# A change to a kernel

A Trainium2 kernel in raw Bass. Each change is traced through the code before it is run; then its result is given, and at the end why.

## The inputs

From the reference program:

~~~python
kernel_name = 'mk_conv_attn_hybrid_d2_conv_nhwc256_f9d7fa'
~~~

The reference program's inputs, by name, type and shape:

~~~text
x: float32 [4, 56, 56, 256]
L0_conv_Wq: float32 [256, 32]
L0_conv_bq: float32 [32]
L0_conv_Wk: float32 [256, 32]
L0_conv_bk: float32 [32]
L0_conv_Wv: float32 [256, 256]
L0_conv_bv: float32 [256]
L0_conv_rpb: float32 [8, 13, 13]
L0_conv_Wp: float32 [256, 256]
L0_conv_bp: float32 [256]
L1_attn_w_qkv: float32 [256, 768]
L1_attn_b_qkv: float32 [768]
L1_attn_w_out: float32 [256, 256]
L1_attn_b_out: float32 [256]
L1_ffn_gate_w: float32 [256, 8]
L1_ffn_gate_b: float32 [8]
L1_ffn_w1: float32 [8, 256, 1024]
L1_ffn_b1: float32 [8, 1024]
L1_ffn_w2: float32 [8, 1024, 256]
L1_ffn_b2: float32 [8, 256]
~~~

## The kernel

This version passes the check below. Parts that the changes do not touch are left out, as marked.

~~~python
from contextlib import ExitStack
import numpy as np
import concourse.bass as bass
from concourse import mybir
F32 = mybir.dt.float32
F32R = mybir.dt.float32r
U32 = mybir.dt.uint32
U8 = mybir.dt.uint8
ALU = mybir.AluOpType
ACT = mybir.ActivationFunctionType
AX_X = mybir.AxisListType.X
B, H, W, C = 4, 56, 56, 256
N = H * W
T = B * N
TT = 112
NT = N // TT
GW = 4 * TT
NG = N // GW
CC = C // 128
NH, HD, LR = 8, 32, 4
K7 = 7
RPB = 2 * K7 - 1
SUB = W // K7
HT = N // NH
TR = HT // H
QT = 29
# ... lines 27 to 31 left out
KT = (N + 127) // 128
KTAIL = N - 128 * (KT - 1)
# ... lines 34 to 39 left out
class Count:
    def __init__(self, eng, sem, base):
        self.eng, self.sem, self.base, self.n = eng, sem, base, 0
    def after(self, instruction):
        self.n += 1
        instruction.then_inc(self.sem, 1)
        self.eng.wait_ge(self.sem, self.base + self.n)
def inverse_root(dve, ch, out, variance, eps, spread, rooted, n):
    dve.tensor_scalar(out, variance, eps, None, ALU.add).then_inc(spread, 1)
    dve.wait_ge(rooted, n)
    ch.after(dve.reciprocal(out, out))
def root(act, out, spread, rooted, n):
    act.wait_ge(spread, n)
    act.activation(out, out, ACT.Sqrt).then_inc(rooted, 1)
def layer0_project(nc, A, S):
    with ExitStack() as ctx:
        def sb(name, shape, dt=F32):
            return ctx.enter_context(nc.sbuf_tensor("p0_" + name, shape, dt))
        def sem(name):
            return ctx.enter_context(nc.semaphore("p0_" + name))
        idn = sb("idn", [TT, TT])
# ... lines 61 to 63 left out
        bqk = sb("bqk", [64, 1])
        sqk = sb("sqk", [64, 1])
        bvb = sb("bvb", [TT, C])
        xs = sb("xs", [TT, NT, C])
        xT = sb("xT", [128, CC, N])
        stats = sb("stats", [128, CC, NG, 6])
        mv = sb("mv", [128, CC, 2])
# ... lines 71 to 73 left out
        rstd = sb("rstd", [128, CC])
        tmp = sb("tmp", [64, 2, GW])
        qkh = sb("qkh", [64, N], F32R)
        qkl = sb("qkl", [64, N], F32R)
        vs = sb("vs", [TT, NT, C])
        idle = sb("idle", [128, 2])
# ... lines 80 to 82 left out
        PS = ctx.enter_context(nc.psum_tensor("p0_ps", [128, 8, 512], F32))
        consts, loaded, turned, copied = sem("consts"), sem("loaded"), sem("turned"), sem("copied")
        stat, grouped, normed, chain = sem("stat"), sem("grouped"), sem("normed"), sem("chain")
        qk_made, qk_read, qk_split = sem("qk_made"), sem("qk_read"), sem("qk_split")
        v_made, v_read, stored, image_done = sem("v_made"), sem("v_read"), sem("stored"), sem("image_done")
        spread, rooted = sem("spread"), sem("rooted")
        rpb_loaded, filled, negated = sem("rpb_loaded"), sem("far_filled"), sem("rpb_negated")
        tables_filled, placed, tiled = sem("tables_filled"), sem("rows_placed"), sem("tiles_placed")
        CHAIN = 5 + NG
        block = ctx.enter_context(nc.Block())
# ... lines 93 to 178 left out
        def _(act):
            with act.Fori(0, B) as b:
                for k in range(CC * NG):
                    g, c = divmod(k, CC)
                    act.wait_ge(turned, b * (CC * NG) + k + 1)
                    act.activation(xT[:, c, GW * g:GW * g + GW], PS[:, k % 4, 0:GW], ACT.Copy).then_inc(copied, 1)
                root(act, rstd[:, :], spread, rooted, b + 1)
                act.wait_ge(image_done, b + 1)
# ... lines 187 to 228 left out
def layer0_attend(nc, A, S):
    with ExitStack() as ctx:
        def sb(name, shape, dt=F32):
            return ctx.enter_context(nc.sbuf_tensor("n0_" + name, shape, dt))
        def sem(name):
            return ctx.enter_context(nc.semaphore("n0_" + name))
        PAD = TR
        KW = 8 * W
        U = 4 * QT
        NLOAD = 16 * (16 + 16 + SUB)
        INVERT, NORM, TURN, COPY, MIX, READ = 2, 3, 4, 5, 9, 14
        NSM, NP, NPT = 4, 6, 12
        BS, BT, BO = 0, 3, 6
        idn = sb("idn", [TT, TT])
        bias = sb("bias", [TT, 4, 5, KW])
# ... lines 244 to 249 left out
        vt = sb("vt", [TT, 4 * NT, HD])
# ... lines 251 to 256 left out
        yT = sb("yT", [128, N])
        PS = ctx.enter_context(nc.psum_tensor("n0_ps", [128, 8, 512], F32))
        consts, zeroed, bias_done = sem("consts"), sem("zeroed"), sem("bias_done")
        bias_loaded = [sem("bias_loaded0"), sem("bias_loaded1")]
        loaded, queries_placed, keys_placed = sem("loaded"), sem("queries_placed"), sem("keys_placed")
        values_placed, scored, maxed = sem("values_placed"), sem("scored"), sem("maxed")
        exped, inverted, normed, turned = sem("exped"), sem("inverted"), sem("normed"), sem("turned")
        copied, mixed, out_read, stored = sem("copied"), sem("mixed"), sem("out_read"), sem("stored")
        steps = sem("steps")
        kv = [first_key_row(r) for r in range(QT)]
        block = ctx.enter_context(nc.Block())
        @block.sync
        def _(sp):
            def load(g, b, it):
# ... lines 271 to 274 left out
                for hh in range(4):
                    tok = g * (4 * HT) + hh * HT
                    for term in range(4):
                        rows = slice(32 * hh + 4 * term, 32 * hh + 4 * term + 4)
# ... lines 279 to 284 left out
                for s in range(SUB):
                    src = S["v0"][b, g * (4 * HT):(g + 1) * (4 * HT), HD * s:HD * s + HD]
# ... lines 287 to 313 left out
        def _(pe):
            pe.wait_ge(consts, 16)
            with pe.Fori(0, 2 * B) as it:
                pe.wait_ge(keys_placed, it + 1)
                pe.wait_ge(queries_placed, it + 1)
                for n in range(4 * QT + MIX):
                    if n < U:
# ... lines 321 to 323 left out
                        rows = slice(32 * hh, 32 * hh + 16)
# ... lines 325 to 354 left out
        def _(dve):
            def read_out(it, r):
# ... lines 357 to 359 left out
                t0, t1 = (7, 14) if r == 0 else (0, 7) if r == QT - 1 else (0, 14)
# ... lines 361 to 366 left out
            with dve.Fori(0, 2) as g:
# ... lines 368 to 373 left out
                dve.sem_inc(steps, 1)
                with dve.Fori(0, B) as b:
                    it = g * B + b
                    dve.wait_ge(loaded, (it + 1) * NLOAD)
                    dve.tensor_copy(qp[:, :].rearrange("p (r s t) -> p r s t", r=QT, s=SUB),
                                    qn[:, :, :].rearrange("p s (r t) -> p r s t", r=QT)).then_inc(queries_placed, 1)
                    for n in range(4 * (QT - 1) + READ + 1):
                        if n < U:
# ... lines 382 to 385 left out
                            dve.sem_inc(steps, 1)
# ... lines 387 to 390 left out
                        if NORM <= n < U + NORM:
                            m = n - NORM
                            dve.wait_ge(inverted, it * U + m + 1)
                            dve.tensor_scalar(P[:, m % NP, :], P[:, m % NP, :], rc[:, m % 8:m % 8 + 1], None,
                                              ALU.mult).then_inc(normed, 1)
                        if INVERT <= n < U + INVERT:
                            m = n - INVERT
                            dve.wait_ge(exped, it * U + m + 1)
                            dve.reciprocal(rc[:, m % 8:m % 8 + 1], rs[:, m % 8:m % 8 + 1]).then_inc(inverted, 1)
                        if n >= READ and (n - READ) % 4 == 0:
                            read_out(it, (n - READ) // 4)
        @block.scalar
        def _(act):
            with act.Fori(0, 2 * B) as it:
                act.wait_ge(loaded, (it + 1) * NLOAD)
                act.activation(vt[:, :, :], vn[:, :, :], ACT.Copy).then_inc(values_placed, 1)
                for n in range(U + COPY):
                    if n < U:
                        act.wait_ge(maxed, it * U + n + 1)
                        if n >= NP:
                            act.wait_ge(turned, it * U + n - NP + 1)
                        act.activation(P[:, n % NP, :], sm[:, n % NSM, :], ACT.Exp, bias=mx[:, n % 8:n % 8 + 1],
                                       scale=-1.0, accum_out=rs[:, n % 8:n % 8 + 1]).then_inc(exped, 1)
                    if n >= COPY:
                        m = n - COPY
                        act.wait_ge(turned, it * U + m + 1)
                        if m >= NPT and m % 4 == 0:
                            act.wait_ge(mixed, it * QT + (m - NPT) // 4 + 1)
                        act.activation(PTs[:, m % NPT, :], PS[0:TT, BT + m % 3, 0:KW], ACT.Copy).then_inc(copied, 1)
                act.wait_ge(mixed, (it + 1) * QT)
        @block.gpsimd
        def _(pool):
            with pool.Fori(0, 2 * B) as it:
                pool.wait_ge(loaded, (it + 1) * NLOAD)
                pool.sem_inc(steps, 1)
                pool.tensor_copy(kp[:, :, :], kn[:, :, :]).then_inc(keys_placed, 1)
                pool.wait_ge(scored, (it + 1) * U)
def layer0_output(nc, A, S):
    with ExitStack() as ctx:
        def sb(name, shape, dt=F32):
            return ctx.enter_context(nc.sbuf_tensor("o0_" + name, shape, dt))
# ... lines 432 to 597 stand in the diff
            return ctx.enter_context(nc.sbuf_tensor("a1_" + name, shape, dt))
        def sem(name):
            return ctx.enter_context(nc.semaphore("a1_" + name))
        QUADS = 2 * B
        STEPS = NG * KT
        MX = 4 * KT * NG
        HMX = KT * NG
        PAIRS = KT // 2
        SUMS = PAIRS + 1
        HS = 4 * STEPS
        LAG = 5
        RING, MAXES = 5, 3
        HEAD_STEPS = 42
        idn = sb("idn", [128, 128])
        ones = sb("ones", [128, HD])
        qp = sb("qp", [98, 4, N], F32R)
        kp = sb("kp", [98, 4, N], F32R)
        hq = sb("hq", [96, N], F32R)
        hk = sb("hk", [96, N], F32R)
        vt = sb("vt", [128, KT, 128])
# ... lines 618 to 622 left out
        P = sb("P", [128, 2 * RING, 2, GW])
        added2 = sb("added2", [128, 6, 2, GW])
        sums = sb("sums", [128, GW])
        y = sb("y", [128, 2, GW])
        yo = sb("yo", [128, 2, GW])
        PS = ctx.enter_context(nc.psum_tensor("a1_ps", [128, 8, 512], F32))
        MAX, MIX, SUM = 3, 6, 7
        consts, cleared, loaded, head_loaded = sem("consts"), sem("cleared"), sem("loaded"), sem("head_loaded")
        keyed, topped, chain, top_turned = sem("keyed"), sem("topped"), sem("chain"), sem("top_turned")
        neg_stored, neg_loaded = sem("neg_stored"), sem("neg_loaded")
        scored, exped, added, mixed, summed = sem("scored"), sem("exped"), sem("added"), sem("mixed"), sem("summed")
# ... lines 634 to 636 left out
        steps = sem("steps")
        CHAIN = 5
        KGROUPS = [(5 * u, min(5 * u + 5, KT)) for u in range(KT // 5)]
        LOADS = 3 * NG + 3 * len(KGROUPS) + len(KGROUPS) + 1
        def rows_of(t):
            return 128 if t < KT - 1 else KTAIL
# ... lines 643 to 652 left out
        block = ctx.enter_context(nc.Block())
        @block.sync
        def _(sp):
            def load_q(m, j):
                for term in range(3):
                    sp.dma_start(qp[32 * term:32 * term + 32, :, GW * j:GW * j + GW].bitcast(F32),
                                 S["q1"][(0, 0, 1)[term], m].rearrange("(h d) n -> d h n", d=HD)
                                 [:, :, GW * j:GW * j + GW]).then_inc(loaded, 16)
            def load_kv(m, u):
                t0, t1 = KGROUPS[u]
                c0, c1 = 128 * t0, min(128 * t1, N)
                for term in range(3):
                    sp.dma_start(kp[32 * term:32 * term + 32, :, c0:c1].bitcast(F32),
# ... lines 666 to 674 stand in the diff
                sp.dma_start(S["neg"][1], negl[:, :].bitcast(F32)).then_inc(neg_stored, 16)
                sp.wait_ge(neg_stored, (m + 1) * 32)
                sp.dma_start(qp[96:98, :, :].bitcast(F32),
                             S["neg"].rearrange("u (h t) p -> u h (t p)", h=4)[:, :, 0:N]).then_inc(neg_loaded, 16)
            def store_y(q, j):
                sp.wait_ge(divided, q * NG + j + 1)
                sp.dma_start(S["y1T"][q, :, GW * j:GW * j + GW], yo[:, j % 2, :]).then_inc(stored[j % 2], 16)
            def quad(q, more):
                m = q + 1
                for n in range(STEPS + 1):
                    if more and n in (1, HEAD_STEPS, 2 * HEAD_STEPS, 3 * HEAD_STEPS):
                        hh = n // HEAD_STEPS
                        sp.wait_ge(keyed, m * MX + HMX * hh)
                        for term in range(3):
                            rows = slice(32 * term, 32 * term + 32)
                            head = slice(HD * hh, HD * hh + HD)
                            sp.dma_start(hq[rows, :].bitcast(F32), S["q1"][(0, 0, 1)[term], m, head, :])\
                              .then_inc(head_loaded, 16)
                            sp.dma_start(hk[rows, :].bitcast(F32), S["k1"][(0, 1, 0)[term], m, head, :])\
# ... lines 694 to 705 left out
            sp.dma_start(idn[:, :], A["eye"]).then_inc(consts, 16)
# ... lines 707 to 717 left out
        def _(pe):
            def product_for_maximum(m, i, q_of, k_of):
# ... lines 720 to 724 left out
                pe.matmul(PS[0:rows_of(t), MAX + i % MAXES, 0:GW], q_of(hh)[:, 128 * t:128 * t + rows_of(t)],
                          k_of(hh)[:, GW * k:GW * k + GW], start=True, stop=True).then_inc(keyed, 1)
            def turn_maxima(m):
                pe.wait_ge(chain, m * CHAIN + 2)
                pe.transpose(PS[0:4 * KT, MAX + 1, 0:128], top[:, :], idn[:, :]).then_inc(top_turned, 1)
            def mix(q, n):
                j, t = divmod(n, KT)
                rows = rows_of(t)
# ... lines 733 to 735 left out
                if rows < 128:
                    pe.sem_inc(steps, 1)
# ... lines 738 to 741 left out
                if t == KT - 1:
# ... lines 743 to 745 left out
                    last.then_inc(summed, 1)
# ... lines 747 to 802 left out
        def _(dve):
# ... lines 804 to 862 left out
        def _(act):
# ... lines 864 to 873 left out
            def quad(q):
                for n in range(STEPS):
                    t = n % KT
                    for hh in range(4):
                        pair = hh // 2
                        if n >= RING and hh % 2 == 0:
                            j0, t0 = divmod(n - RING, KT)
# ... lines 881 to 901 left out
        def _(pool):
            with pool.Fori(0, QUADS) as q:
                for j in range(NG):
                    for u in range(PAIRS):
                        for pair in range(2):
                            n = KT * j + 2 * u
                            a = 2 * (PAIRS * j + u) + pair
                            if pair == 0 and a >= 6:
                                before = PAIRS * j + u - 3
                                pool.wait_ge(summed, q * (SUMS * NG) + sum_number(before // PAIRS, before % PAIRS))
                            pool.wait_ge(exped, q * HS + 4 * (n + 1) + 2 * pair + 2)
                            pool.tensor_tensor(added2[:, a % 6, :, :], P[:, (2 * n + pair) % (2 * RING), :, :],
                                               P[:, (2 * n + 2 + pair) % (2 * RING), :, :], ALU.add).then_inc(added, 1)
                pool.wait_ge(summed, (q + 1) * (SUMS * NG))
def layer1_output(nc, A, S):
    with ExitStack() as ctx:
        def sb(name, shape, dt=F32):
            return ctx.enter_context(nc.sbuf_tensor("o1_" + name, shape, dt))
        def sem(name):
            return ctx.enter_context(nc.semaphore("o1_" + name))
        idn = sb("idn", [TT, TT])
# ... lines 923 to 926 left out
        yT = sb("yT", [128, CC, N])
        ts = sb("ts", [TT, NT, C])
        xn = sb("xn", [TT, 4, C])
        xT = sb("xT", [128, CC, N])
        stats = sb("stats", [TT, NT, 6])
        mv = sb("mv", [TT, NT, 2])
        rstd = sb("rstd", [TT, NT])
        lg = sb("lg", [TT, NT, EXP])
        zero = sb("zero", [1, C])
        idle = sb("idle", [TT, 2])
        spread, rooted = sem("spread"), sem("rooted")
        PS = ctx.enter_context(nc.psum_tensor("o1_ps", [128, 8, 512], F32))
        consts, loaded, made, summed, normed = sem("consts"), sem("loaded"), sem("made"), sem("summed"), sem("normed")
        turned, copied, chain, gated, gate_read = sem("turned"), sem("copied"), sem("chain"), sem("gated"), sem("gate_read")
        zeroed, zero_stored, stored, image_done = sem("zeroed"), sem("zero_stored"), sem("stored"), sem("image_done")
        CHAIN = 4
        block = ctx.enter_context(nc.Block())
# ... lines 944 to 996 left out
        def _(act):
            with act.Fori(0, B) as b:
                root(act, rstd[:, :], spread, rooted, b + 1)
                for k in range(CC * NG):
                    g, c = divmod(k, CC)
                    act.wait_ge(turned, b * (CC * NG) + k + 1)
                    act.activation(xT[:, c, GW * g:GW * g + GW], PS[:, 4 + k % 4, 0:GW], ACT.Copy).then_inc(copied, 1)
                act.wait_ge(image_done, b + 1)
# ... lines 1005 to 1038 left out
def route(nc, A, S):
    with ExitStack() as ctx:
        def sb(name, shape, dt=F32):
            return ctx.enter_context(nc.sbuf_tensor("r_" + name, shape, dt))
        def sem(name):
            return ctx.enter_context(nc.semaphore("r_" + name))
        J = B * NT
# ... lines 1046 to 1061 left out
        before = sb("before", [TT, EXP, J])
        zeros = sb("zeros", [TT, J])
        token = sb("token", [TT, J])
        rows = sb("rows", [TT, J, 2])
        empty = sb("empty", [112, SLOTS // 112, 2])
        PS = ctx.enter_context(nc.psum_tensor("r_ps", [128, 4, 512], F32))
        loaded, chain, told, counted, shifted = sem("loaded"), sem("chain"), sem("told"), sem("counted"), sem("shifted")
        exped, table_cleared, scattered = sem("exped"), sem("table_cleared"), sem("scattered")
        emptied, placed = sem("emptied"), sem("placed")
        block = ctx.enter_context(nc.Block())
# ... lines 1072 to 1076 left out
        def _(sp):
            for dst, src in ((lg[:, :, :], S["logits"]), (back[:, :], A["back"]), (first[:, :], A["first"]),
                             (upper[:, :], A["upper"]), (token[:, :], A["token"])):
                sp.dma_start(dst, src).then_inc(loaded, 16)
            sp.wait_ge(emptied, 2)
            sp.dma_start(S["table"].rearrange("(p a) b -> p a b", p=112), empty[:, :, :]).then_inc(table_cleared, 16)
            sp.wait_ge(table_cleared, 16)
        @block.gpsimd
        def _(pool):
            pool.memset(empty[:, :, 0], float(T)).then_inc(emptied, 1)
            pool.memset(empty[:, :, 1], 0.0).then_inc(emptied, 1)
            pool.wait_ge(table_cleared, 16)
            pool.wait_ge(placed, 1)
            for j in range(J):
                pool.indirect_dma_start(out=S["table"], out_offset=bass.IndirectOffsetOnAxis(ap=slotu[:, j:j + 1], axis=0),
                                        in_=rows[:, j, :], in_offset=None, bounds_check=SLOTS - 1,
                                        oob_is_err=False).then_inc(scattered, 16)
            pool.wait_ge(scattered, 16 * J)
        @block.scalar
        def _(act):
            act.wait_ge(shifted, 1)
            act.activation(e2[:, :, :], e2[:, :, :], ACT.Exp).then_inc(exped, 1)
        @block.tensor
        def _(pe):
            pe.wait_ge(told, 1)
            for half in range(2):
                cols = hot[:, :, :].rearrange("p j e -> p (j e)")[:, half * HALF:half * HALF + HALF]
                pe.matmul(PS[0:TT, half, 0:HALF], upper[:, :], cols, start=True, stop=True).then_inc(counted, 1)
                pe.matmul(PS[0:TT, 2 + half, 0:HALF], ones[:, :], cols, start=True, stop=True).then_inc(counted, 1)
# ... lines 1106 to 1147 left out
def experts(nc, A, S):
    with ExitStack() as ctx:
        def sb(name, shape, dt=F32):
            return ctx.enter_context(nc.sbuf_tensor("e_" + name, shape, dt))
        def sem(name):
            return ctx.enter_context(nc.semaphore("e_" + name))
        FB = FF // 128
        ST = (CAP + 127) // 128
        STAIL = CAP - 128 * (ST - 1)
        SG = (ST + 3) // 4
        idn = sb("idn", [128, 128])
# ... lines 1159 to 1165 left out
        xn = sb("xn", [128, 4, C])
        stats = sb("stats", [128, ST, 6])
        mv = sb("mv", [128, ST, 2])
        rstd = sb("rstd", [128, ST])
        xT = sb("xT", [128, 2, CC, 512])
# ... lines 1171 to 1176 left out
        idle = sb("idle", [128, 2])
        spread, rooted = sem("spread"), sem("rooted")
        PS = ctx.enter_context(nc.psum_tensor("e_ps", [128, 8, 512], F32))
        consts, cleared, told, gathered = sem("consts"), sem("cleared"), sem("told"), sem("gathered")
        loaded = [sem("loaded0"), sem("loaded1")]
        chain, normed, turned, copied = sem("chain"), sem("normed"), sem("turned"), sem("copied")
        hidden, relued, made, finished = sem("hidden"), sem("relued"), sem("made"), sem("finished")
# ... lines 1184 to 1186 left out
        steps = sem("steps")
        CHAIN = 3 * SG + 4 * ST
# ... lines 1189 to 1192 left out
        block = ctx.enter_context(nc.Block())
# ... lines 1194 to 1200 left out
        def _(sp):
            def load(e, p):
                sp.dma_start(tab[:, p, 0:ST - 1, :],
                             S["table"][bass.ds(e * CAP, 128 * (ST - 1)), :].rearrange("(t p) b -> p t b", p=128))\
                  .then_inc(loaded[p], 16)
                sp.dma_start(tab[0:STAIL, p, ST - 1, :], S["table"][bass.ds(e * CAP + 128 * (ST - 1), STAIL), :])\
                  .then_inc(loaded[p], 16)
                sp.dma_start(w1[:, p, :, :], A["w1"][e].rearrange("(c p) n -> p c n", p=128)).then_inc(loaded[p], 16)
                sp.dma_start(w2[:, p, :, :], A["w2"][e].rearrange("(c p) n -> p c n", p=128)).then_inc(loaded[p], 16)
                sp.dma_start(b1[:, p, :], A["b1"][e].rearrange("(c p) -> p c", p=128),
                             allow_slow_non_contiguous=True).then_inc(loaded[p], 16)
                sp.dma_start(b2b[:, p, :], A["b2"][bass.ds(e, 1), :].to_broadcast([128, C])).then_inc(loaded[p], 16)
# ... lines 1213 to 1229 left out
        def _(pool):
# ... lines 1231 to 1251 left out
        def _(pe):
            def turn(e, g):
                tiles = range(4 * g, min(4 * g + 4, ST))
                pe.wait_ge(normed, e * ST + tiles[-1] + 1)
                for c in range(CC):
                    if g >= 1:
                        pe.wait_ge(copied, e * (CC * SG) + (g - 1) * CC + c + 1)
                    for t in tiles:
                        last = pe.transpose(PS[:, c, 128 * (t % 4):128 * (t % 4) + size(t)],
                                            xn[0:size(t), t % 4, 128 * c:128 * c + 128],
                                            idn[0:size(t), 0:size(t)])
                    last.then_inc(turned, 1)
# ... lines 1264 to 1291 left out
        def _(act):
            def expert(i, p, more):
                e = 2 * i + p
                act.wait_ge(loaded[p], (i + 1) * 96)
                for g in range(SG):
                    root(act, rstd[:, 4 * g:min(4 * g + 4, ST)], spread, rooted, e * SG + g + 1)
                    for c in range(CC):
                        act.wait_ge(turned, e * (CC * SG) + g * CC + c + 1)
                        act.activation(xT[:, g % 2, c, 0:width(g)], PS[:, c, 0:width(g)], ACT.Copy).then_inc(copied, 1)
                    if g >= 1:
                        act.wait_ge(made, e * ST + 4 * g)
                    for f in range(FB):
                        n = g * FB + f
                        act.wait_ge(hidden, e * (SG * FB) + n + 1)
                        act.activation(hT[:, f, 0:width(g)], PS[:, 2 + n % 3, 0:width(g)], ACT.Relu,
                                       bias=b1[:, p, f:f + 1]).then_inc(relued, 1)
                act.wait_ge(made, (e + 1) * ST)
            for_experts(act, expert)
        @block.vector
        def _(dve):
# ... lines 1312 to 1314 left out
            dve.memset(tab[:, :, ST - 1, :], float(T)).then_inc(cleared, 1)
            dve.sem_inc(read, 2)
            def tell(i, p):
                dve.wait_ge(loaded[p], (i + 1) * 96)
                dve.tensor_copy(tok[:, p, :], tab[:, p, :, 0]).then_inc(told, 1)
            def expert(i, p, more):
                e = 2 * i + p
                ch = Count(dve, chain, e * CHAIN)
                def finish(t):
                    s = size(t)
                    y_, f_, n_, o_ = (v[0:s, t % 2, :] for v in (y, fin, nan, yf))
                    dve.wait_ge(made, e * ST + t + 1)
                    dve.tensor_tensor(y_, PS[0:s, 5 + t % 2, 0:C], b2b[0:s, p, :], ALU.add).then_inc(read, 1)
# ... lines 1328 to 1340 left out
                    dve.tensor_tensor(o_, o_, xg[0:s, p, t, :], ALU.add).then_inc(finished, 1)
                for g in range(SG):
                    tiles = range(4 * g, min(4 * g + 4, ST))
                    for t in tiles:
# ... lines 1345 to 1347 left out
                        last = dve.bn_stats(stats[0:s, t, :], xg[0:s, p, t, :])
                    ch.after(last)
                    dve.tensor_copy(idle[:, 1:2], idle[:, 0:1])
                    for t in tiles:
                        last = dve.bn_aggr(mv[0:size(t), t, :], stats[0:size(t), t, :])
                    ch.after(last)
                    inverse_root(dve, ch, rstd[:, 4 * g:tiles[-1] + 1], mv[:, 4 * g:tiles[-1] + 1, 1], 1e-5,
                                 spread, rooted, e * SG + g + 1)
                    for t in tiles:
                        s = size(t)
                        if g >= 1:
                            dve.wait_ge(turned, e * (CC * SG) + g * CC)
                        dve.tensor_scalar(xn[0:s, t % 4, :], xg[0:s, p, t, :], mv[0:s, t, 0:1], rstd[0:s, t:t + 1],
                                          ALU.subtract, ALU.mult).then_inc(normed, 1)
# ... lines 1362 to 1364 left out
                        for t in range(4 * g - 4, 4 * g):
                            finish(t)
                for t in range(4 * SG - 4, ST):
                    finish(t)
                assert ch.n == CHAIN, ch.n
            tell(0, 0)
            for_experts(dve, expert)
STAGES = (layer0_project, layer0_attend, layer0_output, layer1_attend, layer1_output, route, experts)
SCRATCH = {
    "toeplitz": [W, NH * RPB, W],
    "bias": [NH, 5, TT, 8 * W],
    "qk0": [B, 2, 64, N],
    "v0": [B, N, C],
    "y0T": [2 * B, 128, N],
# ... lines 1379 to 1385 stand in the diff
    "logits": [TT, B * NT, EXP],
    "table": [SLOTS, 2],
}
INPUTS = {
    "x": "x", "L0_conv_Wq": "Wq0", "L0_conv_bq": "bq0", "L0_conv_Wk": "Wk0", "L0_conv_bk": "bk0",
    "L0_conv_Wv": "Wv0", "L0_conv_bv": "bv0", "L0_conv_rpb": "rpb", "L0_conv_Wp": "Wp0", "L0_conv_bp": "bp0",
    "L1_attn_w_qkv": "w_qkv", "L1_attn_b_qkv": "b_qkv", "L1_attn_w_out": "w_out", "L1_attn_b_out": "b_out",
    "L1_ffn_gate_w": "gate_w", "L1_ffn_gate_b": "gate_b", "L1_ffn_w1": "w1", "L1_ffn_b1": "b1",
    "L1_ffn_w2": "w2", "L1_ffn_b2": "b2",
}
def shape_constants():
    one = np.ones((128, 1), np.float32)
    group = C // 32
    return {
        "eye": np.eye(128, dtype=np.float32),
        "group_mean": np.kron(np.eye(128 // group, dtype=np.float32), np.full((group, group), 1.0 / group, np.float32)),
# ... lines 1402 to 1405 left out
        "token": np.arange(T, dtype=np.float32).reshape(B * NT, TT).T.copy(),
    }
def build(nc, A, S):
    A = dict(A)
# ... lines 1410 to 1414 left out
def kernel(**inputs):
# ... lines 1416 to 1418 left out
    arrays, A = {}, {}
# ... lines 1420 to 1422 left out
        A[short] = nc.dram_tensor("in_" + short, a.shape, mybir.dt.from_np(a.dtype), kind="ExternalInput").ap()
    A["out"] = nc.dram_tensor("result", (B, H, W, C), F32, kind="ExternalOutput").ap()
    S = {n: nc.dram_tensor("scratch_" + n, s, F32, kind="Internal").ap() for n, s in SCRATCH.items()}
# ... lines 1426 to 1428 left out
~~~

## The check

Each version is built for the chip and then run in the instruction-level simulator with its race detector on. The run must end, and the outputs must be finite and agree with the reference within bounds. A version can fail by a data race, a semaphore race, a deadlock, NaN or inf, wrong values, a read of memory that it has not written, or a refusal by the build. The simulator fills memory that was never written with NaN and refuses most reads of bytes that still belong to an earlier tile.

## Change 1, to the kernel above

~~~diff
--- before.py
+++ after.py
@@ -432,166 +432,247 @@
         def sem(name):
             return ctx.enter_context(nc.semaphore("o0_" + name))
         QB = 4
+        G = B * NG
+        RL, RT, RS = 4, 4, 3
         idn = sb("idn", [TT, TT])
         wp = sb("wp", [128, CC, C])
         wqkv = sb("wqkv", [128, CC, 3 * C])
         bqk = sb("bqk", [128, QB])
         bpb = sb("bpb", [TT, C])
-        bvb = sb("bvb", [128, C])
-        yT = sb("yT", [128, CC, N])
-        ts = sb("ts", [TT, NT, C])
-        xn = sb("xn", [TT, 4, C])
-        xT = sb("xT", [128, CC, N])
-        stats = sb("stats", [TT, NT, 6])
-        mv = sb("mv", [TT, NT, 2])
-        rstd = sb("rstd", [TT, NT])
-        tmp = sb("tmp", [128, 2, GW])
-        high = sb("high", [128, 2, N], F32R)
-        low = sb("low", [128, 2, N], F32R)
-        vs = sb("vs", [128, KT, C])
+        bvb = sb("bvb", [TT, C])
+        yT = sb("yT", [128, RL, CC, GW])
+        ts = sb("ts", [TT, RT, 4, C])
+        xn = sb("xn", [TT, 2, 4, C])
+        xT = sb("xT", [128, 2, CC, GW])
+        stats = sb("stats", [TT, 2, 4, 6])
+        mv = sb("mv", [TT, 2, 4, 2])
+        rstd = sb("rstd", [TT, 2, 4])
+        high = sb("high", [128, RS, QB, GW], F32R)
+        low = sb("low", [128, RS, QB, GW], F32R)
+        vs = sb("vs", [TT, RS, 4, C])
         idle = sb("idle", [TT, 2])
+        PS = ctx.enter_context(nc.psum_tensor("o0_ps", [128, 8, 512], F32))
+        PROJ, TURN, QK, VAL = 0, 2, 4, 6
+        consts, shifted, scaled = sem("consts"), sem("shifted"), sem("scaled")
+        loaded = [sem("loaded%d" % k) for k in range(RL)]
+        t_stored = [sem("t_stored%d" % k) for k in range(RT)]
+        qk_stored = [sem("qk_stored%d" % k) for k in range(RS)]
+        v_stored = [sem("v_stored%d" % k) for k in range(RS)]
+        biased, made, summed, normed = sem("biased"), sem("made"), sem("summed"), sem("normed")
+        turned, copied, chain = sem("turned"), sem("copied"), sem("chain")
         spread, rooted = sem("spread"), sem("rooted")
-        steps = sem("steps")
-        PS = ctx.enter_context(nc.psum_tensor("o0_ps", [128, 8, 512], F32))
-        consts, loaded, made, summed, normed = sem("consts"), sem("loaded"), sem("made"), sem("summed"), sem("normed")
-        turned, copied, chain = sem("turned"), sem("copied"), sem("chain")
-        qk_made, qk_read, qk_split = sem("qk_made"), sem("qk_read"), sem("qk_split")
+        qk_made, qk_high, qk_split = sem("qk_made"), sem("qk_high"), sem("qk_split")
         v_made, v_read = sem("v_made"), sem("v_read")
-        part_stored = [sem("part_stored0"), sem("part_stored1")]
-        v_stored, t_stored, image_done = sem("v_stored"), sem("t_stored"), sem("image_done")
-        CHAIN = 4 + QB * NG
         block = ctx.enter_context(nc.Block())
         @block.sync
         def _(sp):
+            def load(k):
+                b, g = divmod(k, NG)
+                if k >= RL:
+                    sp.wait_ge(made, 2 * (k - RL) + 2)
+                    sp.wait_ge(t_stored[k % RT], 16 * (k // RT))
+                    sp.wait_ge(normed, 4 * (k - RT) + 4)
+                at = slice(GW * g, GW * g + GW)
+                sp.dma_start(yT[:, k % RL, :, :], S["y0T"][2 * b:2 * b + 2, :, at].rearrange("c p n -> p c n"))\
+                  .then_inc(loaded[k % RL], 16)
+                sp.dma_start(ts[:, k % RT, :, :], A["x"][b, at, :].rearrange("(j p) c -> p j c", p=TT))\
+                  .then_inc(loaded[k % RL], 16)
+            def store_t(k):
+                b, g = divmod(k, NG)
+                sp.wait_ge(summed, 2 * k + 2)
+                sp.dma_start(S["t0"][b, GW * g:GW * g + GW, :].rearrange("(j p) c -> p j c", p=TT), ts[:, k % RT, :, :])\
+                  .then_inc(t_stored[k % RT], 16)
+            def store_qkv(k):
+                b, g = divmod(k, NG)
+                at = slice(GW * g, GW * g + GW)
+                for q in range(QB):
+                    sp.wait_ge(qk_split, QB * k + q + 1)
+                    for part, src in ((0, high), (1, low)):
+                        sp.dma_start(S["q1" if q < 2 else "k1"][part, b * 2 + q % 2, :, at],
+                                     src[:, k % RS, q, :].bitcast(F32)).then_inc(qk_stored[k % RS], 16)
+                sp.wait_ge(v_read, 2 * k + 2)
+                for g2 in range(2):
+                    sp.dma_start(S["v1"][b * 2 + g2, at, :].rearrange("(j p) d -> p j d", p=TT),
+                                 vs[:, k % RS, :, 128 * g2:128 * g2 + 128]).then_inc(v_stored[k % RS], 16)
+            for dst, src in ((idn[:, :], A["eye"][0:TT, 0:TT]),
+                             (wp[:, :, :], A["Wp0"].rearrange("(c p) n -> p c n", p=128)),
+                             (bpb[:, :], A["bp0"].rearrange("(a n) -> a n", a=1).to_broadcast([TT, C]))):
+                sp.dma_start(dst, src).then_inc(consts, 16)
+            load(0)
+            sp.dma_start(wqkv[:, :, :], A["w_qkv"].rearrange("(c p) n -> p c n", p=128)).then_inc(consts, 16)
             sp.dma_start(bqk[:, :], A["b_qkv"][0:2 * C].rearrange("(q p) -> p q", p=128),
                          allow_slow_non_contiguous=True).then_inc(consts, 16)
-            for dst, src in ((idn[:, :], A["eye"][0:TT, 0:TT]),
-                             (wp[:, :, :], A["Wp0"].rearrange("(c p) n -> p c n", p=128)),
-                             (wqkv[:, :, :], A["w_qkv"].rearrange("(c p) n -> p c n", p=128)),
-                             (bpb[:, :], A["bp0"].rearrange("(a n) -> a n", a=1).to_broadcast([TT, C])),
-                             (bvb[:, :], A["b_qkv"][2 * C:3 * C].rearrange("(a n) -> a n", a=1).to_broadcast([128, C]))):
-                sp.dma_start(dst, src).then_inc(consts, 16)
-            with sp.Fori(0, B) as b:
-                sp.dma_start(yT[:, :, :], S["y0T"][bass.ds(b * 2, 2)].rearrange("c p n -> p c n")).then_inc(loaded, 16)
-                sp.dma_start(ts[:, :, :], A["x"][b].rearrange("(j p) c -> p j c", p=TT)).then_inc(loaded, 16)
-                sp.wait_ge(summed, (b + 1) * NT)
-                sp.dma_start(S["t0"][b].rearrange("(j p) c -> p j c", p=TT), ts[:, :, :]).then_inc(t_stored, 16)
-                for q in range(QB):
-                    sp.wait_ge(qk_split, b * (QB * NG) + (q + 1) * NG)
-                    sp.sem_inc(steps, 1)
-                    for part, src in ((0, high), (1, low)):
-                        sp.dma_start(S["q1" if q < 2 else "k1"][part, b * 2 + q % 2],
-                                     src[:, q % 2, :].bitcast(F32)).then_inc(part_stored[q % 2], 16)
-                sp.wait_ge(v_read, (b + 1) * KT)
-                sp.sem_inc(steps, 1)
-                for g in range(2):
-                    sp.dma_start(S["v1"][b * 2 + g, :, 0:KT - 1, :], vs[:, 0:KT - 1, 128 * g:128 * g + 128])\
-                      .then_inc(v_stored, 16)
-                    sp.dma_start(S["v1"][b * 2 + g, 0:KTAIL, KT - 1, :],
-                                 vs[0:KTAIL, KT - 1, 128 * g:128 * g + 128]).then_inc(v_stored, 16)
-                for w in range(2):
-                    sp.wait_ge(part_stored[w], (b + 1) * (QB * 16))
-                    sp.sem_inc(steps, 1)
-                sp.wait_ge(v_stored, (b + 1) * 64)
-                sp.sem_inc(steps, 1)
-                sp.wait_ge(t_stored, (b + 1) * 16)
-                sp.sem_inc(image_done, 1)
+            sp.dma_start(bvb[:, :], A["b_qkv"][2 * C:3 * C].rearrange("(a n) -> a n", a=1).to_broadcast([TT, C]))\
+              .then_inc(consts, 16)
+            load(1)
+            load(2)
+            for k in range(G + 1):
+                if k + 3 < G:
+                    load(k + 3)
+                if k < G:
+                    store_t(k)
+                if k >= 1:
+                    store_qkv(k - 1)
+            for k in range(RT):
+                sp.wait_ge(t_stored[k], 16 * len(range(k, G, RT)))
+            for k in range(RS):
+                sp.wait_ge(qk_stored[k], 16 * 2 * QB * len(range(k, G, RS)))
+                sp.wait_ge(v_stored[k], 32 * len(range(k, G, RS)))
+        @block.gpsimd
+        def _(pool):
+            pool.wait_ge(consts, 96)
+            pool.tensor_scalar(bqk[:, 0:2], bqk[:, 0:2], float(C) ** -0.5, None, ALU.mult).then_inc(shifted, 1)
+            for c in range(CC):
+                pool.tensor_scalar(wqkv[:, c, 0:C], wqkv[:, c, 0:C], float(C) ** -0.5, None, ALU.mult).then_inc(scaled, 1)
+            for k in range(G):
+                pool.wait_ge(loaded[k % RL], 32 * (k // RL + 1))
+                for u in range(4):
+                    pool.tensor_tensor(ts[:, k % RT, u, :], ts[:, k % RT, u, :], bpb[:, :], ALU.add).then_inc(biased, 1)
         @block.tensor
         def _(pe):
+            def project(k):
+                pe.wait_ge(loaded[k % RL], 32 * (k // RL + 1))
+                for half in range(2):
+                    n = 2 * k + half
+                    if n >= 2:
+                        pe.wait_ge(summed, n - 1)
+                    for u in (2 * half, 2 * half + 1):
+                        for c in range(CC):
+                            last = pe.matmul(PS[0:TT, PROJ + half, C * (u % 2):C * (u % 2) + C],
+                                             yT[:, k % RL, c, TT * u:TT * u + TT], wp[:, c, :],
+                                             start=(c == 0), stop=(c == CC - 1))
+                    last.then_inc(made, 1)
+            def turn(k):
+                pe.wait_ge(normed, 4 * k + 4)
+                for c in range(CC):
+                    if k >= 1:
+                        pe.wait_ge(copied, CC * (k - 1) + c + 1)
+                    for u in range(4):
+                        last = pe.transpose(PS[:, TURN + c, TT * u:TT * u + TT], xn[:, k % 2, u, 128 * c:128 * c + 128],
+                                            idn[:, :])
+                    last.then_inc(turned, 1)
+            def queries_and_keys(k):
+                pe.wait_ge(copied, CC * k + CC)
+                for q in range(QB):
+                    n = QB * k + q
+                    if n >= 2:
+                        pe.wait_ge(qk_split, n - 1)
+                    for c in range(CC):
+                        last = pe.matmul(PS[:, QK + n % 2, 0:GW], wqkv[:, c, 128 * q:128 * q + 128],
+                                         xT[:, k % 2, c, :], start=(c == 0), stop=(c == CC - 1))
+                    last.then_inc(qk_made, 1)
+            def values(k):
+                for half in range(2):
+                    n = 2 * k + half
+                    if n >= 2:
+                        pe.wait_ge(v_read, n - 1)
+                    for u in (2 * half, 2 * half + 1):
+                        for c in range(CC):
+                            last = pe.matmul(PS[0:TT, VAL + half, C * (u % 2):C * (u % 2) + C],
+                                             xT[:, k % 2, c, TT * u:TT * u + TT], wqkv[:, c, 2 * C:3 * C],
+                                             start=(c == 0), stop=(c == CC - 1))
+                    last.then_inc(v_made, 1)
             pe.wait_ge(consts, 96)
-            with pe.Fori(0, B) as b:
-                pe.wait_ge(loaded, (b + 1) * 32)
-                for j in range(NT):
-                    if j >= 4:
-                        pe.wait_ge(summed, b * NT + j - 3)
-                    for c in range(CC):
-                        last = pe.matmul(PS[0:TT, j % 4, 0:C], yT[:, c, TT * j:TT * j + TT], wp[:, c, :],
-                                         start=(c == 0), stop=(c == CC - 1))
-                    last.then_inc(made, 1)
-                for g in range(NG):
-                    pe.wait_ge(normed, b * NT + 4 * g + 4)
-                    if g >= 2:
-                        pe.wait_ge(copied, b * (CC * NG) + 2 * g - 2)
-                    for c in range(CC):
-                        for u in range(4):
-                            last = pe.transpose(PS[:, 4 + (2 * g + c) % 4, TT * u:TT * u + TT],
-                                                xn[:, u, 128 * c:128 * c + 128], idn[:, :])
-                        last.then_inc(turned, 1)
-                pe.wait_ge(copied, (b + 1) * (CC * NG))
-                for n in range(QB * NG):
-                    q, g = divmod(n, NG)
-                    if n >= 4:
-                        pe.wait_ge(qk_read, b * (QB * NG) + n - 3)
-                    for c in range(CC):
-                        last = pe.matmul(PS[:, n % 4, 0:GW], wqkv[:, c, 128 * q:128 * q + 128],
-                                         xT[:, c, GW * g:GW * g + GW], start=(c == 0), stop=(c == CC - 1))
-                    last.then_inc(qk_made, 1)
-                for j in range(KT):
-                    rows = 128 if j < KT - 1 else KTAIL
-                    if j >= 4:
-                        pe.wait_ge(v_read, b * KT + j - 3)
-                    for c in range(CC):
-                        last = pe.matmul(PS[0:rows, 4 + j % 4, 0:C], xT[:, c, 128 * j:128 * j + rows],
-                                         wqkv[:, c, 2 * C:3 * C], start=(c == 0), stop=(c == CC - 1))
-                    last.then_inc(v_made, 1)
-                pe.wait_ge(image_done, b + 1)
+            project(0)
+            pe.wait_ge(scaled, CC)
+            for k in range(G):
+                turn(k)
+                if k + 1 < G:
+                    project(k + 1)
+                queries_and_keys(k)
+                values(k)
         @block.scalar
         def _(act):
-            with act.Fori(0, B) as b:
-                root(act, rstd[:, :], spread, rooted, b + 1)
-                for k in range(CC * NG):
-                    g, c = divmod(k, CC)
-                    act.wait_ge(turned, b * (CC * NG) + k + 1)
-                    act.activation(xT[:, c, GW * g:GW * g + GW], PS[:, 4 + k % 4, 0:GW], ACT.Copy).then_inc(copied, 1)
-                act.wait_ge(image_done, b + 1)
+            def take_turned(k):
+                for c in range(CC):
+                    act.wait_ge(turned, CC * k + c + 1)
+                    if k >= 2 and c == 0:
+                        act.wait_ge(v_made, 2 * (k - 2) + 2)
+                    act.activation(xT[:, k % 2, c, :], PS[:, TURN + c, 0:GW], ACT.Copy).then_inc(copied, 1)
+            def high_of(k, q):
+                n = QB * k + q
+                if k >= RS and q == 0:
+                    act.wait_ge(qk_stored[k % RS], 16 * 2 * QB * (k // RS))
+                act.wait_ge(qk_made, n + 1)
+                act.activation(high[:, k % RS, q, :], PS[:, QK + n % 2, 0:GW], ACT.Identity, bias=bqk[:, q:q + 1])\
+                   .then_inc(qk_high, 1)
+            act.wait_ge(shifted, 1)
+            root(act, rstd[:, 0, :], spread, rooted, 1)
+            for k in range(G):
+                take_turned(k)
+                high_of(k, 0)
+                high_of(k, 1)
+                if k + 1 < G:
+                    root(act, rstd[:, (k + 1) % 2, :], spread, rooted, k + 2)
+                high_of(k, 2)
+                high_of(k, 3)
         @block.vector
         def _(dve):
+            ch = Count(dve, chain, 0)
+            def add_up(k):
+                if k == 0:
+                    dve.wait_ge(consts, 96)
+                for half in range(2):
+                    n = 2 * k + half
+                    dve.wait_ge(biased, 4 * k + 2 * half + 2)
+                    dve.wait_ge(made, n + 1)
+                    t = ts[:, k % RT, 2 * half:2 * half + 2, :]
+                    dve.tensor_tensor(t, PS[0:TT, PROJ + half, 0:2 * C].rearrange("p (u c) -> p u c", u=2), t, ALU.add)\
+                       .then_inc(summed, 1)
+                dve.wait_ge(summed, 2 * k + 1)
+                for u in range(2):
+                    dve.bn_stats(stats[:, k % 2, u, :], ts[:, k % RT, u, :])
+            def spreads(k):
+                dve.wait_ge(summed, 2 * k + 2)
+                for u in range(2, 4):
+                    last = dve.bn_stats(stats[:, k % 2, u, :], ts[:, k % RT, u, :])
+                ch.after(last)
+                dve.tensor_copy(idle[:, 1:2], idle[:, 0:1])
+                for u in range(4):
+                    last = dve.bn_aggr(mv[:, k % 2, u, :], stats[:, k % 2, u, :])
+                ch.after(last)
+                dve.tensor_scalar(rstd[:, k % 2, :], mv[:, k % 2, :, 1], 1e-5, None, ALU.add).then_inc(spread, 1)
+            def normalise(k):
+                dve.wait_ge(rooted, k + 1)
+                ch.after(dve.reciprocal(rstd[:, k % 2, :], rstd[:, k % 2, :]))
+                if k >= 2:
+                    dve.wait_ge(turned, CC * (k - 2) + CC)
+                for u in range(4):
+                    dve.tensor_scalar(xn[:, k % 2, u, :], ts[:, k % RT, u, :], mv[:, k % 2, u, 0:1],
+                                      rstd[:, k % 2, u:u + 1], ALU.subtract, ALU.mult).then_inc(normed, 1)
+            def low_of(k, q):
+                n = QB * k + q
+                if k >= RS and q == 0:
+                    dve.wait_ge(qk_stored[k % RS], 16 * 2 * QB * (k // RS))
+                dve.wait_ge(qk_high, n + 1)
+                dve.scalar_tensor_tensor(low[:, k % RS, q, :], PS[:, QK + n % 2, 0:GW], bqk[:, q:q + 1],
+                                         high[:, k % RS, q, :].bitcast(F32), ALU.add, ALU.subtract).then_inc(qk_split, 1)
+            def value(k, half):
+                n = 2 * k + half
+                if k >= RS and half == 0:
+                    dve.wait_ge(v_stored[k % RS], 32 * (k // RS))
+                dve.wait_ge(v_made, n + 1)
+                dve.tensor_tensor(vs[:, k % RS, 2 * half:2 * half + 2, :],
+                                  PS[0:TT, VAL + half, 0:2 * C].rearrange("p (u c) -> p u c", u=2),
+                                  bvb[:, :].unsqueeze(1).to_broadcast([TT, 2, C]), ALU.add).then_inc(v_read, 1)
             dve.memset(idle[:, :], 0.0)
-            dve.wait_ge(consts, 96)
-            with dve.Fori(0, B) as b:
-                ch = Count(dve, chain, b * CHAIN)
-                dve.wait_ge(loaded, (b + 1) * 32)
-                for j in range(NT):
-                    last = dve.tensor_tensor(ts[:, j, :], ts[:, j, :], bpb[:, :], ALU.add)
-                ch.after(last)
-                for j in range(NT):
-                    dve.wait_ge(made, b * NT + j + 1)
-                    dve.tensor_tensor(ts[:, j, :], PS[0:TT, j % 4, 0:C], ts[:, j, :], ALU.add).then_inc(summed, 1)
-                    if j >= 1:
-                        dve.wait_ge(summed, b * NT + j)
-                        dve.bn_stats(stats[:, j - 1, :], ts[:, j - 1, :])
-                dve.wait_ge(summed, (b + 1) * NT)
-                ch.after(dve.bn_stats(stats[:, NT - 1, :], ts[:, NT - 1, :]))
-                dve.tensor_copy(idle[:, 1:2], idle[:, 0:1])
-                for j in range(NT):
-                    last = dve.bn_aggr(mv[:, j, :], stats[:, j, :])
-                ch.after(last)
-                inverse_root(dve, ch, rstd[:, :], mv[:, :, 1], 1e-5, spread, rooted, b + 1)
-                for j in range(NT):
-                    if j >= 4:
-                        dve.wait_ge(turned, b * (CC * NG) + 2 * (j // 4))
-                    dve.tensor_scalar(xn[:, j % 4, :], ts[:, j, :], mv[:, j, 0:1], rstd[:, j:j + 1],
-                                      ALU.subtract, ALU.mult).then_inc(normed, 1)
-                for n in range(QB * NG):
-                    q, g = divmod(n, NG)
-                    dve.wait_ge(qk_made, b * (QB * NG) + n + 1)
-                    t = tmp[:, n % 2, :]
-                    dve.tensor_scalar(t, PS[:, n % 4, 0:GW], bqk[:, q:q + 1], float(C) ** -0.5 if q < 2 else 1.0,
-                                      ALU.add, ALU.mult).then_inc(qk_read, 1)
-                    if q >= 2 and g == 0:
-                        dve.wait_ge(part_stored[q % 2], b * (QB * 16) + 32)
-                    dve.wait_ge(qk_read, b * (QB * NG) + n + 1)
-                    at = slice(GW * g, GW * g + GW)
-                    ch.after(dve.tensor_copy(high[:, q % 2, at], t))
-                    dve.tensor_tensor(low[:, q % 2, at], t, high[:, q % 2, at].bitcast(F32), ALU.subtract)\
-                       .then_inc(qk_split, 1)
-                for j in range(KT):
-                    rows = 128 if j < KT - 1 else KTAIL
-                    dve.wait_ge(v_made, b * KT + j + 1)
-                    dve.tensor_tensor(vs[0:rows, j, :], PS[0:rows, 4 + j % 4, 0:C], bvb[0:rows, :], ALU.add)\
-                       .then_inc(v_read, 1)
-                assert ch.n == CHAIN
-                dve.wait_ge(image_done, b + 1)
+            add_up(0)
+            spreads(0)
+            normalise(0)
+            dve.wait_ge(shifted, 1)
+            for k in range(G):
+                if k + 1 < G:
+                    add_up(k + 1)
+                low_of(k, 0)
+                if k + 1 < G:
+                    spreads(k + 1)
+                low_of(k, 1)
+                low_of(k, 2)
+                if k + 1 < G:
+                    normalise(k + 1)
+                low_of(k, 3)
+                for half in range(2):
+                    value(k, half)
 def layer1_attend(nc, A, S):
     with ExitStack() as ctx:
         def sb(name, shape, dt=F32):
@@ -666,9 +747,9 @@
                                  S["k1"][(0, 1, 0)[term], m].rearrange("(h d) n -> d h n", d=HD)[:, :, c0:c1])\
                       .then_inc(loaded, 16)
                 full = min(t1, KT - 1)
-                sp.dma_start(vt[:, t0:full, :], S["v1"][m, :, t0:full, :]).then_inc(loaded, 16)
+                sp.dma_start(vt[:, t0:full, :], S["v1"][m, 128 * t0:128 * full, :].rearrange("(t p) d -> p t d", p=128)).then_inc(loaded, 16)
                 if t1 == KT:
-                    sp.dma_start(vt[0:KTAIL, KT - 1, :], S["v1"][m, 0:KTAIL, KT - 1, :]).then_inc(loaded, 16)
+                    sp.dma_start(vt[0:KTAIL, KT - 1, :], S["v1"][m, 128 * (KT - 1):N, :]).then_inc(loaded, 16)
             def move_neg(m):
                 sp.wait_ge(chain, (m + 1) * CHAIN)
                 sp.dma_start(S["neg"][0], negh[:, :].bitcast(F32)).then_inc(neg_stored, 16)
@@ -1379,7 +1460,7 @@
     "t0": [B, N, C],
     "q1": [2, 2 * B, 128, N],
     "k1": [2, 2 * B, 128, N],
-    "v1": [2 * B, 128, KT, 128],
+    "v1": [2 * B, N, 128],
     "neg": [2, 4 * KT, 128],
     "y1T": [2 * B, 128, N],
     "t1": [T + 1, C],
~~~

### Trace

1. The hunks, in order.
 - Declarations of `layer0_output`: whole-image buffers become rings (`yT` RL=4, `ts` RT=4, `xn`, `xT`, `stats`, `mv`, `rstd` of 2, `high`, `low`, `vs` of RS=3). PSUM pairs are PROJ 0-1, TURN 2-3, QK 4-5, VAL 6-7. Semaphores become per slot for DMA.
 - sync: `load`, `store_t`, `store_qkv`, unrolled over G = 28 groups.
 - gpsimd: a new block that scales `bqk` and `wqkv` and adds `bpb` into `ts`.
 - tensor, scalar, vector: rewritten around groups. ACT makes `high`, DVE makes `low`.
 - `layer1_attend`: two `vt` loads use the new `v1` layout.
 - `SCRATCH`: `v1` becomes `[2 * B, N, 128]`.
 The constants are N=3136, GW=448, NG=7, KT=25, KTAIL=64.

2. Constants. `consts` receives idn, wp, bpb, wqkv, bqk, bvb: 6 x 16 = 96, and every wait is 96. ACT waits only for `shifted`, but Pool increments it after its own `pool.wait_ge(consts, 96)`, so bias columns 2 and 3 are covered too. DVE waits for `consts` in `add_up(0)` and for `shifted` before `low_of`. PE waits `scaled` >= 2 before `turn(0)`, hence before any read of the scaled columns. Does scaling before the product change values? (xW+b)/16 equals x(W/16)+b/16, and 1/16 is exact. Columns 0:256 are exactly q 0 and 1, as `bqk[:, 0:2]` is.

3. Loads. Does `load(4)` overwrite slot 0 too early? It waits `made` >= 2 (PE finished yT 0), `t_stored[0]` >= 16 (the store finished) and `normed` >= 4 (the last DVE read of ts 0). Pool's add was waited for by DVE through `biased`. A middle trip, k=14: `made` >= 22, `t_stored[2]` >= 48 from stores 2, 6, 10, `normed` >= 44, all of group 10. The last, k=27: `made` >= 48, `t_stored[3]` >= 96, six stores (3 to 23). `loaded[k % RL]` receives 32 per use, and the next use begins only after PE and Pool have passed the present wait. The Trainium skill's DMA page warns that two DMAs in flight on one semaphore blur intermediate values; here every wait is for the full sum of all issued, so none is blurred.

4. The sum. Pool's `biased` >= 4k+2 covers u=0,1, and +4 covers u=2,3. Both operands are in SBUF, legal for Pool, and each add touches its own u slice. `add_up` reads one PSUM tensor of 2x256 fp32 (one bank, 2 KiB) and one SBUF tensor. It then waits `summed` >= 2k+1 before `bn_stats` of u=0,1; `spreads` waits 2k+2 before u=2,3. Does PE reuse PROJ early? n=2 waits `summed` >= 1, the reader of n=0 in the same bank; n=55 waits 54, index 53. Two accumulation groups share the bank, but the first has stopped before the second starts, and the PSUM page says that `first_mm` clears bits and not data, so columns 0:256 survive.

5. Statistics, in-place on two slots. Does `bn_stats` of k+1 overwrite stats that `bn_aggr(k-1)` still reads? That aggregate was followed by `ch.after`. Do the new `mv` and `rstd` meet reads of `normalise(k-2)`? Between them DVE waited for chain increments of `spreads(k-1)` and `normalise(k-1)`, later on the strict FIFO. Same-engine reads after writes: the last `bn_stats`, the last `bn_aggr` and `reciprocal` all have `ch.after`; each last-in-list has an earlier one in the same FIFO, and the `idle` copy intervenes before the first aggregate. `rstd` goes to ACT through `spread` and back through `rooted`. The memset of `idle` precedes waited DVE instructions. These close.

6. Turning. `xn` slot k%2 is rewritten after `turned` >= 2(k-2)+2. PE turn waits `normed` >= 4k+4 and, for bank TURN+c, `copied` >= 2(k-1)+c+1, exactly the copy of that bank. ACT rewrites `xT` slot k%2 after `v_made` >= 2(k-2)+2; PE ran the q/k products of k-2 before those values, and matmuls complete in order. PE reads xT after `copied` >= 2k+2.

7. QK banks. Could ACT and DVE meet in one bank? For n, ACT reads bank 4+n%2 and increments `qk_high`; DVE waits n+1 before reading that bank. While DVE reads n, ACT may read n+1 in the other bank. PE writes n only after `qk_split` >= n-1, i.e. index n-2, so both readers of that bank are done. n=2 waits 1; n=111 waits 110. `low` = (PS + bias) - high, with one PSUM input, a pointer scalar in SBUF and one SBUF tensor, all from partition 0. ACT's fp32 affine with scale 1 and the DVE add give the same sum. The Trainium skill does not say how an ACT write to F32R rounds; the same split takes its remainder from whatever was written, so high+low still holds.

8. Store rings. `high`/`low` slot k%3 take 8 DMAs x 16 = 128 = `16 * 2 * QB`. k=3 waits `qk_stored[0]` >= 128 on ACT and on DVE; `store_qkv(3)` cannot start before `qk_split` 13, after both waits. k=27 waits `qk_stored[0]` >= 1152, nine stores (0 to 24). `vs`: 2 DMAs = 32 per slot, waited at half 0. The VAL bank waits `v_read` >= n-1. End waits: t 7 x 16 on each; qk 10, 9, 9 x 128; v 10, 9, 9 x 32. `store_qkv(27)` runs at k=28, so the totals are met.

9. Deadlock. Iteration k, DVE: add_up(k+1), low0, spreads(k+1), low1, low2, normalise(k+1), low3, values. ACT: copies, high0, high1, root(k+1), high2, high3. PE: turn(k), project(k+1), four products, values(k). add_up(k+1) needs project(k+1), behind turn(k), which needs normalise(k), already issued. PE product 2 needs low0, which needs only high0. root(k+1) needs spreads(k+1), before low1, and high2 follows it, as low2 requires; normalise(k+1) needs that root. Values(k) on PE need `v_read` of k-1, issued in DVE's previous trip. The first trip: sync issues loads 0 to 3 unconditionally. Middle, sync k=10: `load(13)` needs group 9 normalised (DVE trip 8), `store_t(10)` needs trip 9, `store_qkv(9)` needs trip 9. DVE's trip 9 needs only load(10), issued at sync k=7, and stores of group 6. Last, k=27: no add_up, root or project of 28; every engine has the same guard `k + 1 < G`. No cycle.

10. `v1`. The writer puts token 448g+112j+p at row `at` "(j p)", from `vs[p, j]`, whose rows are tokens TT*u+p. The reader takes 128t0:128full as "(t p)", giving vt[p, t] = token 128t+p, as before. Tail 3072:3136 is 64 rows into `vt[0:KTAIL]`. The DMA count behind LOADS is unchanged. Every row of N is written, 7 x 448 = 3136. `q1`/`k1` likewise get every `at` slice.

11. Operands and space. Buffers shrink against whole-image ones. Transposes take [112,128] to [128,112] with idn [112,112]. `bvb` broadcasts [TT,2,C] against matching PSUM and `vs` shapes. The stage drops `image_done` with its loops, and the new end waits replace it for DRAM.

12. Forecast: no fault was found. The riskiest access is DVE's second read of the QK bank after ACT, with PE refilling it; `dve.wait_ge(qk_high, n + 1)` and `pe.wait_ge(qk_split, n - 1)` close it. What remains is builder acceptance of the ACT write to F32R and the broadcast form. The version should pass.

Verdict before the run: it passes the check (chance of passing: 86 in 100).

### Result

The version passed the check.

## Why change 1 passed

A near version failed with a data race:

~~~text
PsumBankConflict: PSUM bank conflict (core 0): DVE READ(o0_ps) and the earlier PE WRITE(o0_ps) both use PSUM bank 0, partitions 0-31, and nothing orders them: the earlier instruction is PE instruction #8868 and engine DVE is only synchronized with PE instructions through #8866.
Prior Instruction I-6116 :  PE Matmult out=[dt.float32@o0_ps_set+256:[[4096, 112], [1, 256]]] in=[dt.float32@o0_wp_set+256:[[512, 128], [1, 256]], dt.float32@o0_yT_set+560:[[3584, 128], [1, 112]]] start_tensor_calc=False stop_tensor_calc=True tile_size=(128, 128) tile_position=(0, 0)  update:S[o0_made]++1
[cut]
~~~

From that version to this one (the hunks that bear on the fault; 5 others are left out):

~~~diff
--- before.py
+++ after.py
@@ -533,12 +533,13 @@
             def project(k):
                 pe.wait_ge(loaded[k % RL], 32 * (k // RL + 1))
-                for u in range(4):
-                    n = 4 * k + u
-                    if n >= 4:
-                        pe.wait_ge(summed, n - 3)
-                    for c in range(CC):
-                        last = pe.matmul(PS[0:TT, PROJ + u // 2, C * (u % 2):C * (u % 2) + C],
-                                         yT[:, k % RL, c, TT * u:TT * u + TT], wp[:, c, :],
-                                         start=(c == 0), stop=(c == CC - 1))
+                for half in range(2):
+                    n = 2 * k + half
+                    if n >= 2:
+                        pe.wait_ge(summed, n - 1)
+                    for u in (2 * half, 2 * half + 1):
+                        for c in range(CC):
+                            last = pe.matmul(PS[0:TT, PROJ + half, C * (u % 2):C * (u % 2) + C],
+                                             yT[:, k % RL, c, TT * u:TT * u + TT], wp[:, c, :],
+                                             start=(c == 0), stop=(c == CC - 1))
                     last.then_inc(made, 1)
             def turn(k):
@@ -562,12 +563,13 @@
                     last.then_inc(qk_made, 1)
             def values(k):
-                for u in range(4):
-                    n = 4 * k + u
-                    if n >= 4:
-                        pe.wait_ge(v_read, n - 3)
-                    for c in range(CC):
-                        last = pe.matmul(PS[0:TT, VAL + u // 2, C * (u % 2):C * (u % 2) + C],
-                                         xT[:, k % 2, c, TT * u:TT * u + TT], wqkv[:, c, 2 * C:3 * C],
-                                         start=(c == 0), stop=(c == CC - 1))
+                for half in range(2):
+                    n = 2 * k + half
+                    if n >= 2:
+                        pe.wait_ge(v_read, n - 1)
+                    for u in (2 * half, 2 * half + 1):
+                        for c in range(CC):
+                            last = pe.matmul(PS[0:TT, VAL + half, C * (u % 2):C * (u % 2) + C],
+                                             xT[:, k % 2, c, TT * u:TT * u + TT], wqkv[:, c, 2 * C:3 * C],
+                                             start=(c == 0), stop=(c == CC - 1))
                     last.then_inc(v_made, 1)
             pe.wait_ge(consts, 96)
@@ -611,16 +613,19 @@
                 if k == 0:
                     dve.wait_ge(consts, 96)
-                for u in range(4):
-                    n = 4 * k + u
-                    dve.wait_ge(biased, n + 1)
+                for half in range(2):
+                    n = 2 * k + half
+                    dve.wait_ge(biased, 4 * k + 2 * half + 2)
                     dve.wait_ge(made, n + 1)
-                    t = ts[:, k % RT, u, :]
-                    dve.tensor_tensor(t, PS[0:TT, PROJ + u // 2, C * (u % 2):C * (u % 2) + C], t, ALU.add).then_inc(summed, 1)
-                    if u >= 1:
-                        dve.wait_ge(summed, n)
-                        dve.bn_stats(stats[:, k % 2, u - 1, :], ts[:, k % RT, u - 1, :])
+                    t = ts[:, k % RT, 2 * half:2 * half + 2, :]
+                    dve.tensor_tensor(t, PS[0:TT, PROJ + half, 0:2 * C].rearrange("p (u c) -> p u c", u=2), t, ALU.add)\
+                       .then_inc(summed, 1)
+                dve.wait_ge(summed, 2 * k + 1)
+                for u in range(2):
+                    dve.bn_stats(stats[:, k % 2, u, :], ts[:, k % RT, u, :])
             def spreads(k):
-                dve.wait_ge(summed, 4 * k + 4)
-                ch.after(dve.bn_stats(stats[:, k % 2, 3, :], ts[:, k % RT, 3, :]))
+                dve.wait_ge(summed, 2 * k + 2)
+                for u in range(2, 4):
+                    last = dve.bn_stats(stats[:, k % 2, u, :], ts[:, k % RT, u, :])
+                ch.after(last)
                 dve.tensor_copy(idle[:, 1:2], idle[:, 0:1])
                 for u in range(4):
@@ -643,11 +648,12 @@
                 dve.scalar_tensor_tensor(low[:, k % RS, q, :], PS[:, QK + n % 2, 0:GW], bqk[:, q:q + 1],
                                          high[:, k % RS, q, :].bitcast(F32), ALU.add, ALU.subtract).then_inc(qk_split, 1)
-            def value(k, u):
-                n = 4 * k + u
-                if k >= RS and u == 0:
+            def value(k, half):
+                n = 2 * k + half
+                if k >= RS and half == 0:
                     dve.wait_ge(v_stored[k % RS], 32 * (k // RS))
                 dve.wait_ge(v_made, n + 1)
-                dve.tensor_tensor(vs[:, k % RS, u, :], PS[0:TT, VAL + u // 2, C * (u % 2):C * (u % 2) + C], bvb[:, :],
-                                  ALU.add).then_inc(v_read, 1)
+                dve.tensor_tensor(vs[:, k % RS, 2 * half:2 * half + 2, :],
+                                  PS[0:TT, VAL + half, 0:2 * C].rearrange("p (u c) -> p u c", u=2),
+                                  bvb[:, :].unsqueeze(1).to_broadcast([TT, 2, C]), ALU.add).then_inc(v_read, 1)
             dve.memset(idle[:, :], 0.0)
             add_up(0)
~~~

The place most easily broken is the pairing of two output groups in one PSUM bank. `project` puts u=0 and u=1 both in bank PROJ + 0, at columns 0:256 and 256:512. What keeps it right is that `last.then_inc(made, 1)` stands after both u of a half, and DVE's `dve.wait_ge(made, n + 1)` precedes one read of `0:2 * C`. Going back, `pe.wait_ge(summed, n - 1)` holds PE until that read is done.

The near version incremented `made` after every u. Its named PE write is at `o0_ps_set+256` with yT offset 560 = 448 + 112: c=1, u=1, slot 0, the last matmul of u=1. DVE is synchronized only through #8866, two matmuls before #8868, which fits u=0's last one. So the reader is likely DVE's `add_up` of u=0, while PE still wrote u=1 in the same bank. Disjoint columns do not help: the rule, in the message and in the Trainium skill's PSUM page, goes by bank and 32-partition quadrant.

The near version's `values` and `value` had the same shape on banks 6 and 7; no run shows a conflict there (not run). This version increments `v_made` per half as well.

On a chip. No chip run of this version is shown, and a pass in the simulator leaves that open.

The trace in hindsight. The forecast was right. Step 4 decided most: it saw that DVE reads a whole bank and that PE refills it only after `summed`. It did not say that `made` comes after the second u, which is the ordering the near version lacked, and step 8 checked only the refill side of the VAL banks. Step 12 ranked the QK banks riskiest instead.

Step 9, "which needs only high0": false; `low_of(k, 0)` also waits for `qk_stored[k % RS]` from k=3. Step 9, "every engine has the same guard `k + 1 < G`": false; sync uses `k + 3 < G` and Pool has none. Neither opens a cycle. Step 1 lists `xn` among the whole-image buffers; false: it was `[TT, 4, C]`, one group, and it doubles to `[TT, 2, 4, C]`, so step 11's shrinking does not hold for it, though the buffers together shrink.

The pass settles the doubt of step 12 about the builder accepting the ACT write to F32R and the broadcast operand.

To carry over. When a change packs two matmul groups into one PSUM bank and quadrant, check that the count the reader waits for is reached only after the last write there, as well as that the refill waits for the reader; disjoint columns do not separate them.
